# A change to a kernel

A Trainium2 kernel in raw Bass. Each change is traced through the code before it is run; then its result is given, and at the end why.

## The inputs

From the reference program:

~~~python
kernel_name = 'mk_gps_d1_gnn_r8_9a4c16'
~~~

The reference program's inputs, by name, type and shape:

~~~text
x: float32 [6250, 256]
src: int32 [106250]
dst: int32 [106250]
L0_gnn_Wq: float32 [256, 256]
L0_gnn_bq: float32 [256]
L0_gnn_Wk: float32 [256, 256]
L0_gnn_bk: float32 [256]
L0_gnn_Wv: float32 [256, 256]
L0_gnn_bv: float32 [256]
L0_gnn_Wo: float32 [256, 256]
L0_gnn_bo: float32 [256]
L0_mix_Wqkv: float32 [256, 768]
L0_mix_Wproj: float32 [256, 256]
L0_mix_bproj: float32 [256]
L0_mix_ln_g: float32 [256]
L0_mix_ln_b: float32 [256]
L0_mix_Wg1: float32 [256, 64]
L0_mix_bg1: float32 [64]
L0_mix_Wg2: float32 [64, 256]
L0_mix_bg2: float32 [256]
L0_ffn_Wg: float32 [256, 8]
L0_ffn_bg: float32 [8]
L0_ffn_W1: float32 [8, 256, 512]
L0_ffn_b1: float32 [8, 512]
L0_ffn_W2: float32 [8, 512, 256]
L0_ffn_b2: float32 [8, 256]
~~~

## The kernel

This version passes the check below. Parts that the changes do not touch are left out, as marked.

~~~python
from contextlib import ExitStack, contextmanager
import concourse.bass as bass
from concourse import mybir
F32 = mybir.dt.float32
BF16 = mybir.dt.bfloat16
I32 = mybir.dt.int32
U32 = mybir.dt.uint32
ALU = mybir.AluOpType
ACT = mybir.ActivationFunctionType
AX = mybir.AxisListType.X
P = 128
N = 6250
# ... lines 13 to 16 left out
KC = C // P
NT = (N + P - 1) // P
TPG = 4
GN = TPG * P
NG = (NT + TPG - 1) // TPG
# ... lines 22 to 75 left out
def build(nc, A, out):
    ctx = ExitStack()
    with ctx:
# ... lines 79 to 84 left out
        W = dict(
# ... lines 86 to 89 left out
            x2=dram("x2_d", [NPAD, C], F32), xl=dram("x2_normed", [NPAD, C], F32),
# ... lines 91 to 94 left out
        ident = sbp("ident", [P, P], F32)
        S = {}
        s_const = sem("const_loaded")
        with nc.Block() as block:
            @block.sync
            def _(sp):
                sp.dma_start(ident[:, :], A["ident"]).then_inc(s_const, 16)
                sp.wait_ge(s_const, 16)
        ctxbd = sbp("ctxbd", [P, KC, C], F32)
# ... lines 104 to 109 left out
        with ExitStack() as qx:
            q3 = qx.enter_context(nc.sbuf_tensor("q_parts", [P, NTP, 3, C], BF16))
            with stage(nc) as sem:
                node_tables(nc, A, W, sem, ident, q3, kmax)
            with stage(nc) as sem:
                mix_context(nc, A, W, sem, ident, kmax, ctxbd)
            with ExitStack() as bx:
# ... lines 117 to 120 left out
                with stage(nc) as sem:
                    histogram(nc, A, W, sem, ident, rc, lo, hi, pos_base)
                with stage(nc) as sem:
                    sort_edges(nc, A, W, sem, ident, rc, lo, hi, pos_base)
            with stage(nc) as sem:
                load_sorted(nc, A, W, sem, ident, rowf, rowl, coli, tmap)
            with stage(nc) as sem:
                edge_scores(nc, A, W, sem, rowl, coli, tmap, q3, score)
        with stage(nc) as sem:
            softmax_edges(nc, A, W, sem, ident, rowf, score)
        first = sbp("first_expert", [P, NTP, NEXP], F32)
        second = sbp("second_expert", [P, NTP, NEXP], F32)
        with ExitStack() as ax:
# ... lines 134 to 136 left out
            with stage(nc) as sem:
                combine(nc, A, W, sem, ident, ctxbd, acc, first, second)
# ... lines 139 to 143 left out
        with stage(nc) as sem:
            route(nc, A, W, sem, ident, first, second, slot_i, slot_g, emap, weights)
        with stage(nc) as sem:
            experts(nc, A, W, sem, ident, emap, weights)
        with stage(nc) as sem:
            finish(nc, A, W, sem, slot_g, out)
def node_tables(nc, A, W, sem, ident, q3, kmax):
    with ExitStack() as cx:
# ... lines 152 to 182 left out
        pA = ps("pA", [P, 2 * C])
        pB = ps("pB", [P, 2 * C])
# ... lines 185 to 218 left out
        with nc.Block() as block:
# ... lines 220 to 269 left out
            def _(v):
# ... lines 271 to 310 left out
                def evacuate(i, j, first=False):
# ... lines 312 to 318 left out
                    v.tensor_tensor(qf[:, j, :], pA[:, 0:C], bq[:, :], ALU.add).then_inc(q_done, 1)
                    v.tensor_scalar(kvm[:, j, 0:C], pA[:, C:2 * C], vmask[:, bass.ds(TPG * i + j, 1)], None,
                                    ALU.add).then_inc(km_done, 1)
                    v.wait_ge(proj_b, TPG * i + j + 1)
                    v.tensor_tensor(kv[:, j, :], pB[:, :], bkv[:, :], ALU.add).then_inc(kv_done, 1)
# ... lines 324 to 363 left out
            def _(a):
# ... lines 365 to 370 left out
                def xn_copy(n, x):
                    a.wait_ge(xn_turned, n + 1)
                    a.copy(xnT[:, x, :, :], pT[:, :, :]).then_inc(xnT_done, 1)
# ... lines 374 to 378 left out
                def linear_v(i, j, first=False):
# ... lines 380 to 382 left out
                    a.copy(kvm[:, j, C:2 * C], pC[:, :]).then_inc(vm_read, 1)
                def middle_of_q(i):
                    a.wait_ge(q_rest, i + 1)
                    a.copy(q3[:, bass.ds(TPG * i, TPG), 1, :], qr[:, :, :]).then_inc(q_mid, 1)
                def group(i, x, first=False, last=False):
# ... lines 388 to 401 left out
                    a.copy(q3[:, bass.ds(TPG * i, TPG), 0, :], qf[:, :, :]).then_inc(q_high, 1)
# ... lines 403 to 418 left out
            def _(pe):
                def turn(dst, src, seen):
                    for j in range(TPG):
                        for k in range(KC):
                            t = pe.transpose(dst[:, k, j * P:(j + 1) * P], src[:, j, k * P:(k + 1) * P], ident[:, :])
                    t.then_inc(seen, 1)
                def project(i, x, j, first=False):
                    parts = ((pA, 0, 2 * C, proj_a, (q_done, km_done)), (pB, 2 * C, 4 * C, proj_b, (kv_done,)),
# ... lines 427 to 459 left out
def mix_context(nc, A, W, sem, ident, kmax, ctxbd):
    with ExitStack() as cx:
# ... lines 462 to 490 left out
        with nc.Block() as block:
# ... lines 492 to 510 left out
            def _(v):
# ... lines 512 to 514 left out
                for k in range(KC):
                    v.tensor_scalar(diag[:, k * P:(k + 1) * P], ident[:, :], kcol[:, k:k + 1], None,
# ... lines 517 to 532 left out
                for k in range(KC):
                    v.scalar_tensor_tensor(out=ctxbd[:, k, :], in0=pctx[:, k, 0:C], scalar=rsum[:, k:k + 1],
# ... lines 535 to 545 left out
            def _(pe):
                for k in range(KC):
                    t = pe.transpose(pk[:, k * P:(k + 1) * P], kmax[:, k * P:(k + 1) * P], ident[:, :])
# ... lines 549 to 572 left out
def histogram(nc, A, W, sem, ident, rc, lo, hi, pos_base):
# ... lines 574 to 718 left out
def sort_edges(nc, A, W, sem, ident, rc, lo, hi, pos_base):
    with ExitStack() as cx:
# ... lines 721 to 731 left out
        before = sb("before", [EL, SB_, EL], BF16)
# ... lines 733 to 758 left out
        with nc.Block() as block:
# ... lines 760 to 766 left out
            def _(v):
# ... lines 768 to 791 left out
                v.tensor_copy(idb[:, :], ident[:, :]).then_inc(idb_done, 1)
# ... lines 793 to 802 left out
            def _(a):
                def turned_copy(i):
                    a.wait_ge(turned, i + 1)
                    a.copy(oht[:, :, :], pt[:, 0:SB_, 0:EL]).then_inc(oht_done, 1)
                turned_copy(0)
                with a.Fori(0, NB) as i:
                    for s in range(SB_):
                        a.wait_ge(step, i * SB_ + s + 1)
                        a.copy(seen[:, s, :], pseen[:, 0:NT]).then_inc(snap, 1)
                        if s == 0:
                            a.copy(ohtf[:, :, :], pt[:, 0:SB_, 0:EL]).then_inc(ohtf_done, 1)
# ... lines 814 to 827 left out
            def _(pe):
# ... lines 829 to 857 left out
                pe.matmul(pseen[:, 0:NT], ident[:, :], pos_base[:, :], start=True, stop=False,
# ... lines 859 to 868 left out
def load_sorted(nc, A, W, sem, ident, rowf, rowl, coli, tmap):
    LP = ST // 8
    with ExitStack() as cx:
# ... lines 872 to 891 left out
        with nc.Block() as block:
# ... lines 893 to 917 left out
            def _(pe):
                pe.wait_ge(lf_done, 2)
                for k, dst in ((0, pr), (1, pc)):
                    for c in range(8):
                        t = pe.transpose(dst[:, c, 0:LP], lf[:, k, c, :], ident[0:LP, 0:LP])
                t.then_inc(turned, 1)
def edge_scores(nc, A, W, sem, rowl, coli, tmap, q3, score):
    with ExitStack() as cx:
# ... lines 926 to 949 left out
        with nc.Block() as block:
            @block.sync
            def _(sp):
                sp.dma_start(iota[:, :], A["iota"]).then_inc(c_in, 16)
                sp.dma_start(idf[:, :], A["ident"]).then_inc(c_in, 16)
# ... lines 955 to 997 left out
            def _(a):
                with a.Fori(0, NHB // 2) as i:
                    for x in range(2):
                        a.wait_ge(turned, 2 * i + x + 1)
                        a.copy(oht[:, x, :, :], pt[:, x, 0:HB * P].rearrange("p (s n) -> p s n", s=HB)).then_inc(oht_done, 1)
# ... lines 1003 to 1032 left out
def softmax_edges(nc, A, W, sem, ident, rowf, score):
    L = GPC * P
    G = 5
    with ExitStack() as cx:
# ... lines 1037 to 1042 left out
        cut = sb("cut", [P, L + 1])
# ... lines 1044 to 1080 left out
        with nc.Block() as block:
# ... lines 1082 to 1162 left out
            def _(a):
                with a.Fori(0, GPC // G) as i:
                    a.wait_ge(turned, i + 1)
                    a.copy(st_s[:, :, :, :], s_view[:, bass.ds(i * G, G), :, :]).then_inc(s_staged, 1)
                    a.wait_ge(turned, i + 2)
                    a.copy(sT[:, bass.ds(i * G * P, G * P)].rearrange("p (g e) -> p g e", g=G),
# ... lines 1169 to 1172 left out
                a.copy(st_s[:, :, :, :].rearrange("p g c h -> p g (c h)"),
                       fwd[:, 0:G * P].rearrange("p (g e) -> p g e", g=G)).then_inc(staged2, 1)
                with a.Fori(0, GPC // G - 1) as i:
                    a.wait_ge(turned2, i + 1)
                    a.copy(st_s[:, :, :, :].rearrange("p g c h -> p g (c h)"),
                           fwd[:, bass.ds((i + 1) * G * P, G * P)].rearrange("p (g e) -> p g e", g=G)).then_inc(staged2, 1)
            @block.tensor
            def _(pe):
                with pe.Fori(0, GPC // G) as i:
                    pe.wait_ge(s_staged, i + 1)
                    pe.wait_ge(rows_staged, i + 1)
                    for g in range(G):
                        pe.transpose(p_s[:, g, :], st_s[:, g, :, :].rearrange("p c h -> p (c h)"), ident[:, :])
                        t = pe.transpose(p_r[:, g, :], st_r[:, g, :, :].rearrange("p c h -> p (c h)"), ident[:, :])
# ... lines 1187 to 1189 left out
                with pe.Fori(0, GPC // G) as i:
                    pe.wait_ge(staged2, i + 1)
                    for g in range(G):
                        t = pe.transpose(p_s[:, g, :], st_s[:, g, :, :].rearrange("p c h -> p (c h)"), ident[:, :])
# ... lines 1194 to 1196 left out
def aggregate(nc, A, W, sem, rowl, coli, tmap, score, acc):
    with ExitStack() as cx:
# ... lines 1199 to 1217 left out
        with nc.Block() as block:
# ... lines 1219 to 1232 left out
            def _(a):
                def put(i, x, first=False):
# ... lines 1235 to 1237 left out
                    a.copy(w[:, x, :, C:C + H], score[:, bass.ds(hb * HB, HB), :]).then_inc(p_put, 1)
# ... lines 1239 to 1306 left out
def combine(nc, A, W, sem, ident, ctxbd, acc, first, second):
    with ExitStack() as cx:
# ... lines 1309 to 1328 left out
        qmT = sb("qmT", [P, KC, GN])
# ... lines 1330 to 1343 left out
        xl = sb("xl", [P, TPG, C])
        xlT = sb("xlT", [P, KC, GN])
# ... lines 1346 to 1350 left out
        pA = ps("pA", [P, KC, GN])
        pB = ps("pB", [P, KC, GN])
# ... lines 1353 to 1355 left out
        names = ["w_in", "t_in", "x_in", "bsum_done", "qm_ps", "qm_done", "o_ps", "hg_ps", "hg_done", "g_ps", "g_done", "pr_done",
                 "z_done", "rz_done", "gn_done", "gn_turned", "gnT_done", "y_ps", "xb_done", "x2_done", "stats", "aggr", "var",
                 "std", "rstd", "xl_done", "xl_turned", "xlT_done", "gs_ps", "gs_done", "top_done", "tidx_done", "tif_done",
# ... lines 1359 to 1362 left out
        with nc.Block() as block:
            @block.sync
            def _(sp):
                for dst, n in wnames:
                    full = dst[:, :, :] if len(dst.shape) == 3 else dst[:, :]
                    sp.dma_start(full, A[n]).then_inc(s["w_in"], 16)
                def load_turned(i):
                    sp.dma_start(xnT[:, :, :], W["xnT"][:, :, bass.ds(i * GN, GN)]).then_inc(s["t_in"], 16)
                    sp.dma_start(xmT[:, :, :], W["xmT"][:, :, bass.ds(i * GN, GN)]).then_inc(s["t_in"], 16)
                def load_x(i):
                    sp.dma_start(xg[:, :, :], rows(A["x"], i)).then_inc(s["x_in"], 16)
                def store(i):
                    sp.wait_ge(s["x2_done"], TPG * i + TPG)
                    sp.wait_ge(s["xl_done"], TPG * i + TPG)
                    sp.dma_start(rows(W["x2"], i), x2[:, :, :]).then_inc(s["stored"], 16)
                    sp.dma_start(rows(W["xl"], i), xl[:, :, :]).then_inc(s["stored"], 16)
                def next_inputs(i):
                    sp.wait_ge(s["xb_done"], i + 1)
                    load_x(i + 1)
                load_turned(0)
                load_x(0)
                sp.wait_ge(s["zero_done"], 1)
                for n in range(XFILL):
                    sp.dma_start(W["xs"][n * XROWS:(n + 1) * XROWS, :].rearrange("(p t) c -> p t c", p=P),
                                 zero[:, :, :]).then_inc(s["xs_filled"], 16)
                sp.wait_ge(s["hg_ps"], 1)
                load_turned(1)
                next_inputs(0)
                with sp.Fori(1, NG - 1) as i:
                    sp.wait_ge(s["hg_ps"], i + 1)
                    load_turned(i + 1)
                    store(i - 1)
                    next_inputs(i)
                store(NG - 2)
                store(NG - 1)
                sp.wait_ge(s["stored"], 32 * NG)
                sp.wait_ge(s["xs_filled"], 16 * XFILL)
            @block.vector
            def _(v):
                v.wait_ge(s["w_in"], 16 * len(wnames))
                v.tensor_tensor(bsum[:, :], bo[:, :], bpr[:, :], ALU.add).then_inc(s["bsum_done"], 1)
                v.wait_ge(s["bsum_done"], 1)
                want_stats = counter(v, "x2_stats_want", TPG)
                want_gs = counter(v, "scores_want", 1)
                want_top = counter(v, "top_want", TPG)
                def graph_out(i, first=False):
                    v.tensor_scalar(z[:, :, :], acc[:, bass.ds(i * TPG, TPG), C:C + H], 1e-30, None,
                                    ALU.max).then_inc(s["z_done"], 1)
                    v.wait_ge(s["z_done"], i + 1)
                    if not first:
                        v.wait_ge(s["gn_done"], TPG * i)
                        v.wait_ge(s["gn_turned"], i)
                    v.reciprocal(rz[:, :, :], z[:, :, :]).then_inc(s["rz_done"], 1)
                    v.wait_ge(s["rz_done"], i + 1)
                    for j in range(TPG):
                        v.tensor_tensor(gn[:, j, :].rearrange("p (d h) -> p d h", h=H),
                                        acc[:, bass.ds(i * TPG + j, 1), 0:C].rearrange("p o (d h) -> p (o d) h", h=H),
                                        bc(rz[:, j, :].unsqueeze(1), [P, D, H]), ALU.mult).then_inc(s["gn_done"], 1)
                def gated(i):
                    v.wait_ge(s["o_ps"], i + 1)
                    v.wait_ge(s["g_done"], KC * i + KC)
                    v.tensor_tensor(prT[:, :, :], pB[:, :, :], gT[:, :, :], ALU.mult).then_inc(s["pr_done"], 1)
                def biased_x(i):
                    v.wait_ge(s["x_in"], 16 * i + 16)
                    v.tensor_tensor(xb[:, :, :], xg[:, :, :], bc(bsum[:, :].unsqueeze(1), [P, TPG, C]), ALU.add)\
                     .then_inc(s["xb_done"], 1)
                def sums_and_norm(i, first=False, last=False):
                    if not first:
                        v.wait_ge(s["stored"], 32 * i)
                    v.wait_ge(s["xb_done"], i + 1)
                    v.wait_ge(s["y_ps"], i + 1)
                    for j in range(TPG):
                        v.tensor_tensor(x2[:, j, :], xb[:, j, :], pD[:, j // 2, (j % 2) * C:(j % 2 + 1) * C], ALU.add)\
                         .then_inc(s["x2_done"], 1)
                    for j in range(TPG):
                        v.wait_ge(s["x2_done"], TPG * i + j + 1)
                        v.bn_stats(st[:, j, :], x2[:, j, :]).then_inc(s["stats"], 1)
                    passed(v, s["stats"], want_stats, TPG, TPG * (i + 1) if last else None)
                    for j in range(TPG):
                        v.bn_aggr(mv[:, j, :], st[:, j, :]).then_inc(s["aggr"], 1)
                    v.wait_ge(s["aggr"], TPG * i + TPG)
                    v.tensor_scalar(ve[:, :], mv[:, :, 1], EPS, None, ALU.add).then_inc(s["var"], 1)
                    v.wait_ge(s["std"], i + 1)
                    v.reciprocal(rs[:, :], sd[:, :]).then_inc(s["rstd"], 1)
                    v.wait_ge(s["rstd"], i + 1)
# ... lines 1448 to 1453 stand in the diff
                                    bc(bgt[:, :].unsqueeze(1), [P, TPG, NEXP]), ALU.add).then_inc(s["gs_done"], 1)
                    passed(v, s["gs_done"], want_gs, 1, i + 1 if last else None)
                    for j in range(TPG):
                        v.max(top[:, j, :], gs[:, j, :]).then_inc(s["top_done"], 1)
                    passed(v, s["top_done"], want_top, TPG, TPG * (i + 1) if last else None)
                    for j in range(TPG):
                        v.max_index(tidx[:, j, :], top[:, j, :], gs[:, j, :]).then_inc(s["tidx_done"], 1)
                    v.wait_ge(s["tidx_done"], TPG * i + TPG)
                    v.tensor_copy(tif[:, :, :], tidx[:, :, :]).then_inc(s["tif_done"], 1)
                    v.wait_ge(s["tif_done"], i + 1)
                    sh = [P, TPG, NEXP]
                    for rank, mask, done in ((0, first, "m1_done"), (1, second, "m2_done")):
                        v.tensor_tensor(mask[:, bass.ds(i * TPG, TPG), :], bc(iota[:, :].unsqueeze(1), sh),
                                        bc(tif[:, :, rank:rank + 1], sh), ALU.is_equal).then_inc(s[done], 1)
                    v.wait_ge(s["m1_done"], i + 1)
                    v.wait_ge(s["m2_done"], i + 1)
                graph_out(0, first=True)
                gated(0)
# ... lines 1472 to 1477 stand in the diff
                graph_out(2)
                with v.Fori(2, NG - 1) as i:
                    sums_and_norm(i - 1)
                    gated(i)
                    biased_x(i)
                    best_two(i - 1)
                    graph_out(i + 1)
                sums_and_norm(NG - 2, last=True)
                gated(NG - 1)
                biased_x(NG - 1)
                best_two(NG - 2, last=True)
                sums_and_norm(NG - 1, last=True)
                best_two(NG - 1, last=True)
            @block.gpsimd
            def _(g):
                g.memset(zero[:, :, :], 0.0).then_inc(s["zero_done"], 1)
            @block.scalar
            def _(a):
# ... lines 1496 to 1504 stand in the diff
                    if not first:
                        std(i - 1)
                    a.wait_ge(s["gn_turned"], i + 1)
# ... lines 1508 to 1515 stand in the diff
                a.wait_ge(s["w_in"], 16 * len(wnames))
                group(0, first=True)
# ... lines 1518 to 1531 stand in the diff
                    for j in range(TPG):
                        for k in range(KC):
                            t = pe.matmul(pG[:, j * NEXP:(j + 1) * NEXP], xlT[:, k, j * P:(j + 1) * P], wgt[:, k, :],
                                          start=(k == 0), stop=(k == KC - 1))
                    t.then_inc(s["gs_ps"], 1)
                def group(i, first=False):
                    pe.wait_ge(s["t_in"], 32 * i + 32)
                    for m in range(KC):
                        for k in range(KC):
                            t = pe.matmul(pA[:, m, :], wqm[:, k, m * P:(m + 1) * P], xnT[:, k, :], start=(k == 0), stop=(k == KC - 1))
                    t.then_inc(s["qm_ps"], 1)
                    pe.wait_ge(s["gn_done"], TPG * i + TPG)
                    if not first:
                        pe.wait_ge(s["x2_done"], TPG * i)
                    for j in range(TPG):
                        for k in range(KC):
                            t = pe.transpose(pD[:, k, j * P:(j + 1) * P], gn[:, j, k * P:(k + 1) * P], ident[:, :])
                    t.then_inc(s["gn_turned"], 1)
# ... lines 1550 to 1555 stand in the diff
                        t = pe.matmul(pD[:, m, :], wg2[:, m * P:(m + 1) * P], hgT[:, :], start=True, stop=True)
# ... lines 1557 to 1569 stand in the diff
                    for j in range(TPG):
                        o = pD[:, j // 2, (j % 2) * C:(j % 2 + 1) * C]
                        for k in range(KC):
                            pe.matmul(o, prT[:, k, j * P:(j + 1) * P], wpr[:, k, :], start=(k == 0), stop=False)
                        for k in range(KC):
                            t = pe.matmul(o, gnT[:, k, j * P:(j + 1) * P], wo[:, k, :], start=False, stop=(k == KC - 1))
                    t.then_inc(s["y_ps"], 1)
                pe.wait_ge(s["w_in"], 16 * len(wnames))
                group(0, first=True)
                with pe.Fori(1, NG) as i:
                    group(i)
                turn_xl(NG - 1)
                expert_scores(NG - 1)
def route(nc, A, W, sem, ident, first, second, slot_i, slot_g, emap, weights):
    TE = NT * NEXP
    with ExitStack() as cx:
        def sb(n, s, d=F32):
            return cx.enter_context(nc.sbuf_tensor("r_" + n, s, d))
        def ps(n, s, d=F32):
            return cx.enter_context(nc.psum_tensor("r_" + n, s, d))
        valid = sb("valid", [P, NT])
        dump = sb("dump", [P, 2, NT])
        triu = sb("triu", [P, P])
        jcol = sb("jcol", [P, 1])
        ones = sb("ones", [P, P])
        zero = sb("zero", [P, NT])
        pick = sb("pick", [P, 2, NT, NEXP])
        both = sb("both", [P, NT, NEXP])
        incl = sb("incl", [P, NT, NEXP])
        tot = sb("tot", [P, NT, NEXP])
        t1 = sb("t1", [P, NEXP], I32)
        t2 = sb("t2", [P, NEXP], I32)
        t3 = sb("t3", [P, NEXP], I32)
        tiles = sb("tiles", [P, NEXP])
        tincl = sb("tincl", [P, NEXP])
        base = sb("base", [P, NEXP])
        at0 = sb("at0", [P, NT, NEXP])
        at1 = sb("at1", [P, NT, NEXP])
        at = sb("at", [P, NT, NEXP])
        own = sb("own", [P, 2, NT, NEXP])
        slot = sb("slot", [P, 2, NT])
        slotd = sb("slotd", [P, 2, NT])
        cmp = sb("cmp", [P, NEXP])
        ecol = sb("ecol", [P, 1])
        ecol2 = sb("ecol2", [P, 1])
        ecoli = sb("ecoli", [P, 1], I32)
        xr = sb("xr", [P, 2, RT, C])
        ix = sb("ix", [P, 2, RT, 2], I32)
        pw = ps("pw", [P, TE])
        pt = ps("pt", [P, TE])
        c_in = sem("r_c_in")
        filled = sem("r_filled")
        step = sem("r_step")
        counted = sem("r_counted")
        e_out = sem("r_e_out")
        w_in = sem("r_weights_in")
        x_in = [sem(f"r_x_in{x}") for x in range(2)]
        staged = sem("r_staged")
        landed = [sem(f"r_landed{x}") for x in range(2)]
        NI = NT // RT
        with nc.Block() as block:
            @block.sync
            def _(sp):
                for d, n in ((valid[:, :], "valid"), (dump[:, :, :], "dump"), (triu[:, :], "triu"), (jcol[:, :], "jcol")):
                    sp.dma_start(d, A[n]).then_inc(c_in, 16)
                def load(i, x):
                    sp.dma_start(xr[:, x, :, :], W["xl"][bass.ds(i * RT * P, RT * P), :].rearrange("(j p) c -> p j c", p=P))\
                      .then_inc(x_in[x], 16)
                for x in range(2):
                    load(x, x)
                for d, n in zip(weights, ("w1", "w2", "b1", "b2")):
                    full = d[:, :, :, :] if len(d.shape) == 4 else d[:, :, :]
                    sp.dma_start(full, A[n]).then_inc(w_in, 16)
                sp.wait_ge(step, ROUTE_STEPS)
                sp.dma_start(W["emap"].rearrange("a (p o) -> p (a o)", o=1), ecoli[:, :]).then_inc(e_out, 16)
                sp.wait_ge(e_out, 16)
                sp.dma_start(emap[:, :], W["emap"]).then_inc(e_out, 16)
                for i in range(2, NI):
                    sp.wait_ge(landed[i % 2], 16 * 2 * RT * (i // 2))
                    load(i, i % 2)
# ... lines 1650 to 1717 left out
def experts(nc, A, W, sem, ident, emap, weights):
    with ExitStack() as cx:
# ... lines 1720 to 1733 left out
        py = ps("py", [P, 2, 512])
# ... lines 1735 to 1745 left out
        with nc.Block() as block:
# ... lines 1747 to 1789 left out
            def _(a):
# ... lines 1791 to 1794 left out
                with a.Fori(0, EXT // 2) as i:
                    for x in range(2):
                        a.wait_ge(h_turned, 2 * i + x + 1)
                        a.copy(hT[:, x, :, :], pt[:, x, :, :]).then_inc(hT_done, 1)
                        gelu(2 * i + x + 1, 1 - x)
            @block.tensor
            def _(pe):
                def turn_x(t, r):
                    pe.wait_ge(x_in[r % XR], 16 * (t[0] + r // XR) + 16)
                    for k in range(KC):
                        m = pe.transpose(px[:, r % 2, k * P:(k + 1) * P], x[:, r % XR, k * P:(k + 1) * P], ident[:, :])
# ... lines 1806 to 1812 left out
                def four(i, es):
                    for r in range(XR):
                        t = XR * i + r
                        pe.wait_ge(h_done, t + 1)
                        for c in range(HC):
                            m = pe.transpose(pt[:, r % 2, c, :], h[:, r % 2, c * P:(c + 1) * P], ident[:, :])
# ... lines 1819 to 1911 left out
def kernel(**inputs):
# ... lines 1913 to 1929 left out
    arrays = {
# ... lines 1931 to 1935 left out
        "ident": np.eye(P, dtype=f32), "iota": np.broadcast_to(ar(P, dtype=f32)[None, :], (P, P)).copy(),
# ... lines 1937 to 1943 left out
        "iota8": np.broadcast_to(ar(NEXP, dtype=f32)[None, :], (P, NEXP)).copy(),
        "w1": np.ascontiguousarray(a["L0_ffn_W1"].reshape(NEXP, KC, P, HID).transpose(2, 1, 0, 3)),
        "w2": np.ascontiguousarray(a["L0_ffn_W2"].reshape(NEXP, HC, P, C).transpose(2, 1, 0, 3)),
        "b1": np.broadcast_to(a["L0_ffn_b1"][None], (P, NEXP, HID)).copy(),
        "b2": np.broadcast_to(a["L0_ffn_b2"][None], (P, NEXP, C)).copy(),
        "valid": is_node, "jcol": ar(P, dtype=f32)[:, None].copy(),
# ... lines 1950 to 1958 left out
~~~

## The check

Each version is built for the chip and then run in the instruction-level simulator with its race detector on. The run must end, and the outputs must be finite and agree with the reference within bounds. A version can fail by a data race, a semaphore race, a deadlock, NaN or inf, wrong values, a read of memory that it has not written, or a refusal by the build. The simulator fills memory that was never written with NaN and refuses most reads of bytes that still belong to an earlier tile.

## Change 1, to the kernel above

~~~diff
--- before.py
+++ after.py
@@ -1448,6 +1448,9 @@
                     for j in range(TPG):
                         v.tensor_scalar(xl[:, j, :], x2[:, j, :], mv[:, j, 0:1], rs[:, j:j + 1],
                                         ALU.subtract, ALU.mult).then_inc(s["xl_done"], 1)
+                def xl_copy(i):
+                    v.wait_ge(s["xl_turned"], i + 1)
+                    v.tensor_copy(xlT[:, :, :], pA[:, :, :]).then_inc(s["xlT_done"], 1)
                 def best_two(i, last=False):
                     v.wait_ge(s["gs_ps"], i + 1)
                     v.tensor_tensor(gs[:, :, :], pG[:, 0:TPG * NEXP].rearrange("p (j e) -> p j e", j=TPG),
@@ -1472,6 +1475,7 @@
                 biased_x(0)
                 graph_out(1)
                 sums_and_norm(0, first=True)
+                xl_copy(0)
                 gated(1)
                 biased_x(1)
                 best_two(0)
@@ -1496,9 +1500,6 @@
                 def std(i):
                     a.wait_ge(s["var"], i + 1)
                     a.activation(sd[:, :], ve[:, :], ACT.Sqrt).then_inc(s["std"], 1)
-                def xl_copy(i):
-                    a.wait_ge(s["xl_turned"], i + 1)
-                    a.copy(xlT[:, :, :], pB[:, :, :]).then_inc(s["xlT_done"], 1)
                 def group(i, first=False):
                     a.wait_ge(s["qm_ps"], i + 1)
                     a.copy(qmT[:, :, :], pA[:, :, :]).then_inc(s["qm_done"], 1)
@@ -1508,8 +1509,6 @@
                     a.copy(gnT[:, :, :], pD[:, :, :]).then_inc(s["gnT_done"], 1)
                     a.wait_ge(s["hg_ps"], i + 1)
                     a.activation(hgT[:, :], pH[0:GH, :], ACT.Gelu, bias=bg1[:, 0:1]).then_inc(s["hg_done"], 1)
-                    if not first:
-                        xl_copy(i - 1)
                     a.wait_ge(s["g_ps"], i + 1)
                     for k in range(KC):
                         a.activation(gT[:, k, :], pD[:, k, :], ACT.Sigmoid, bias=bg2[:, k:k + 1]).then_inc(s["g_done"], 1)
@@ -1518,14 +1517,13 @@
                 with a.Fori(1, NG) as i:
                     group(i)
                 std(NG - 1)
-                xl_copy(NG - 1)
             @block.tensor
             def _(pe):
                 def turn_xl(i):
                     pe.wait_ge(s["xl_done"], TPG * i + TPG)
                     for j in range(TPG):
                         for k in range(KC):
-                            t = pe.transpose(pB[:, k, j * P:(j + 1) * P], xl[:, j, k * P:(k + 1) * P], ident[:, :])
+                            t = pe.transpose(pA[:, k, j * P:(j + 1) * P], xl[:, j, k * P:(k + 1) * P], ident[:, :])
                     t.then_inc(s["xl_turned"], 1)
                 def expert_scores(i):
                     pe.wait_ge(s["xlT_done"], i + 1)
@@ -1550,6 +1548,11 @@
                     for k in range(KC):
                         t = pe.matmul(pH[0:GH, :], wg1[:, k, :], xmT[:, k, :], start=(k == 0), stop=(k == KC - 1))
                     t.then_inc(s["hg_ps"], 1)
+                    pe.wait_ge(s["qm_done"], i + 1)
+                    for m in range(KC):
+                        for k in range(KC):
+                            t = pe.matmul(pB[:, m, :], ctxbd[:, k, m * P:(m + 1) * P], qmT[:, k, :], start=(k == 0), stop=(k == KC - 1))
+                    t.then_inc(s["o_ps"], 1)
                     pe.wait_ge(s["gnT_done"], i + 1)
                     pe.wait_ge(s["hg_done"], i + 1)
                     for m in range(KC):
@@ -1557,13 +1560,6 @@
                     t.then_inc(s["g_ps"], 1)
                     if not first:
                         turn_xl(i - 1)
-                        pe.wait_ge(s["xlT_done"], i)
-                    pe.wait_ge(s["qm_done"], i + 1)
-                    for m in range(KC):
-                        for k in range(KC):
-                            t = pe.matmul(pB[:, m, :], ctxbd[:, k, m * P:(m + 1) * P], qmT[:, k, :], start=(k == 0), stop=(k == KC - 1))
-                    t.then_inc(s["o_ps"], 1)
-                    if not first:
                         expert_scores(i - 1)
                     pe.wait_ge(s["pr_done"], i + 1)
                     pe.wait_ge(s["g_done"], KC * i + KC)
~~~

### Trace

1. The hunks, in order.
 - Vector gains `def xl_copy(i)`, which waits `xl_turned` >= i+1, copies `pA` to `xlT`, and increments `xlT_done`.
 - The Vector prologue gains `xl_copy(0)` between `sums_and_norm(0, first=True)` and `gated(1)`.
 - Scalar loses its `xl_copy` definition (`pB` to `xlT`), the call `xl_copy(i - 1)` in `group`, and the closing `xl_copy(NG - 1)`.
 - Tensor's `turn_xl` now writes `pA` instead of `pB`.
 - The `o_ps` matmuls into `pB` and their `qm_done` wait move up behind `hg_ps`.
 - `pe.wait_ge(s["xlT_done"], i)` ahead of the `pB` matmuls goes. `expert_scores(i - 1)` follows `turn_xl(i - 1)` directly.

2. Is the new operand legal? `v.tensor_copy(xlT[:, :, :], pA[:, :, :])` has one PSUM input, fp32, and an SBUF output. The Trainium skill's PSUM page lets VectorE read any dtype from PSUM. `pA` and `xlT` are both `[P, KC, GN]`. Legal.

3. Could `turn_xl(i-1)` overwrite `pA` before Scalar has read the qm result? Tensor has already passed `pe.wait_ge(s["qm_done"], i + 1)`, and that increment comes from `a.copy(qmT..., pA...)`. Could the qm matmuls of group i+1 overwrite `pA` under Vector's copy? `expert_scores(i-1)` waits for `xlT_done` >= i before group i ends, so the copy has completed. Both directions are covered.

4. Could the earlier `pB` matmuls of group i hit Vector's read in `gated(i-1)`? Group i-1 waited `pr_done` >= i before its y matmuls, so that read has finished. `prT` is rewritten in `gated(i)` only after `o_ps` >= i+1, and the y matmuls of group i-1 precede those matmuls on Tensor. The Trainium skill's TensorE page says matmuls complete in program order.

5. `qmT` is rewritten by Scalar after `qm_ps` >= i+1, with the o matmuls of group i-1 ahead on Tensor. `xlT` is rewritten after `xl_turned`, which follows the previous `expert_scores`. `xl` is rewritten in `sums_and_norm(i)` after `y_ps` >= i+1, which lies behind `turn_xl(i-1)`. `pD` keeps its `x2_done` and `g_done` waits.

6. Group 0 by hand. Vector runs `graph_out(0)`, giving `gn_done` 4. Tensor issues qm, turns gn, issues hg, passes `qm_done` 1, issues o and g, skips the xl part, and passes `pr_done` 1 from `gated(0)`. It then gives `y_ps` 1. Vector's `biased_x(0)` and `graph_out(1)` follow.

7. Group 1. Vector's `sums_and_norm(0)` gives `x2_done` 4 and `var` 1, Scalar's `std(0)` gives `std` 1, and `xl_done` reaches 4. Tensor needs `gn_done` 8 and `x2_done` 4, both present, and goes through hg, o (`o_ps` 2) and g. `turn_xl(0)` then gives `xl_turned` 1. Vector's `xl_copy(0)` gives `xlT_done` 1, so `expert_scores(0)` runs and `gs_ps` becomes 1. `gated(1)` lets `y_ps` become 2. The prologue has no cycle.

8. Who performs the copies for later groups? The Vector loop as printed is `with v.Fori(2, NG - 1) as i:` with `sums_and_norm(i - 1)`, `gated(i)`, `biased_x(i)`, `best_two(i - 1)`, `graph_out(i + 1)`. No hunk touches it, and it holds no `xl_copy`. The tail has `sums_and_norm(NG - 2, last=True)` through `best_two(NG - 1, last=True)`, again without one. `best_two` and `sums_and_norm` as printed contain no increment of `xlT_done` either. Scalar's producers are all removed.

9. Group 2, with NT = 49 and NG = 13, so this trip runs. Vector in trip i=2 runs `sums_and_norm(1)`. It needs `stored` 32 from `store(0)`, which sync issues in its own trip 1 after `hg_ps` 2, and `y_ps` 2. `xl_done` becomes 8. Tensor passes `gn_done` 12 from `graph_out(2)` and `x2_done` 8, issues o and g, and `turn_xl(1)` gives `xl_turned` 2. Then `expert_scores(1)` executes `pe.wait_ge(s["xlT_done"], i + 1)`, a wait for 2. The value is 1 and no instruction is left that raises it.

10. The others at that point: Vector completes `gated(2)` and `biased_x(2)`, then sits in `best_two(1)` on `gs_ps` >= 2, which only `expert_scores(1)` would supply. Scalar finishes the sigmoids of group 2 and, in group 3, waits for `qm_ps` 4. Sync reaches `store(2)` in its trip 3 at the latest, and stops. No timeout or alternative producer frees them.

11. Weighing: the bank reuse and the reordered matmuls hold up under their waits, so no race is met before the stop. The missing copies for groups 1 to 12 stop Tensor in group 2 on every schedule. The forecast is a hang, with `xlT_done` stuck at 1 while 2 is awaited.

Verdict before the run: it deadlocks (chance of passing: 2 in 100).

### Result

The version deadlocked.

~~~text
DeadlockException: Deadlock detected!
simulate(): machine quiescent with 47 timeline(s) still parked — deadlock:
  core 0 I-5343: parked on SemWait { wait: SyncWait { sync_type: semaphore, id: 123, ant_name: Some("c_gs_ps"), wait_mode: sem_ge_reg, wait_value: None, wait_reg: Some("DVE_DVE___fori_5276_i_snap_5279") }, receive_overhead_ns: 7 }
  core 0 I-5551: parked on SemWait { wait: SyncWait { sync_type: semaphore, id: 243, ant_name: Some("c_qm_ps"), wait_mode: sem_ge_reg, wait_value: None, wait_reg: Some("Activation_tmp_5548") }, receive_overhead_ns: 8 }
  core 0 I-5668: parked on SemWait { wait: SyncWait { sync_type: semaphore, id: 124, ant_name: Some("c_xlT_done"), wait_mode: sem_ge_reg, wait_value: None, wait_reg: Some("PE_PE___fori_5611_i_snap_5614") }, receive_overhead_ns: 29 }
[cut]
~~~

## Trying a fix

Steps 8 and 9 found the fault: I-5668 is Tensor on c_xlT_done; I-5343 (Vector, c_gs_ps) and I-5551 (Scalar, c_qm_ps) follow from it. Vector must supply the copies for groups 1 to 12, each after its group's sums_and_norm and before its best_two, as in the prologue.

~~~diff
--- before.py
+++ after.py
@@ -1483,4 +1483,5 @@
                 with v.Fori(2, NG - 1) as i:
                     sums_and_norm(i - 1)
+                    xl_copy(i - 1)
                     gated(i)
                     biased_x(i)
@@ -1488,8 +1489,10 @@
                     graph_out(i + 1)
                 sums_and_norm(NG - 2, last=True)
+                xl_copy(NG - 2)
                 gated(NG - 1)
                 biased_x(NG - 1)
                 best_two(NG - 2, last=True)
                 sums_and_norm(NG - 1, last=True)
+                xl_copy(NG - 1)
                 best_two(NG - 1, last=True)
             @block.gpsimd
~~~

The prologue gives one copy, the loop ten and the tail two, so xlT_done reaches 13 and every expert_scores is served. Each copy needs only turn_xl, which Tensor reaches before it waits for that trip's gated. The main risk is a race on pA or pG that the hang hid; qm_done and xlT_done order pA, and best_two precedes the next copy on Vector, which protects pG. Chance of passing: 93 in 100.

The patched version passed the check.

The run confirms that the three added calls end the hang and that the outputs agree, in the simulator only, as the patched version was not run on a chip. The patch cures the fault: it supplies the data in `xlT` with each increment. It gives up no part of the change. A single call at the end of `sums_and_norm`, replacing the separate ones, would give the same order; no run tested that.

## Why change 1 failed

The rule comes from the code: a wait needs an increment that some instruction issues, and here each increment also stands for a copy that must be made. Before the change, Scalar's `xl_copy(i - 1)` in `group` and its closing `xl_copy(NG - 1)` covered every group. A chip would hang too, since the Trainium skill's hang-debugging page names an unsatisfiable semaphore wait as a cause (not run).

The trace in hindsight. The forecast was right. Steps 8 and 9 decided it.

Step 10 is false in "Sync reaches `store(2)` in its trip 3 at the latest". Trip 3 first waits for `hg_ps` >= 4, and Tensor, stopped in group 2, has raised it only to 3, so sync stops before `store(2)`. The cause is untouched by this.

The failing run stops too early to settle the overlap arguments of steps 3 to 5 for later groups. The patched version, which shares those lines, supports them in the simulator only.

To carry over. When a helper that increments a semaphore moves to another engine, count its calls in the prologue, loop and tail of the new engine against every wait on that semaphore, because a correct first call lets only the first group through.
